# A change to a kernel

A Trainium2 kernel in raw Bass. Each change is traced through the code before it is run; then its result is given, and at the end why.

## The inputs

The reference program's inputs, by name, type and shape:

~~~text
x: float32 [6250, 128]
src: int32 [200000]
dst: int32 [200000]
L0_gnn_w: float32 [256, 128]
L0_gnn_a: float32 [128, 1]
L1_gnn_W: float32 [128, 128]
L1_gnn_A_left: float32 [4, 32, 1]
L1_gnn_A_right: float32 [4, 32, 1]
L1_gnn_residual_projection: float32 [128, 128]
~~~

## The kernel

This version passes the check below. Parts that the changes do not touch are left out, as marked.

~~~python
from contextlib import ExitStack
import concourse.bass as bass
from concourse import mybir
F32 = mybir.dt.float32
BF16 = mybir.dt.bfloat16
I32 = mybir.dt.int32
U32 = mybir.dt.uint32
ALU = mybir.AluOpType
ACT = mybir.ActivationFunctionType
AX = mybir.AxisListType
RMAX = bass.bass_isa.ReduceOp.max
P = 128
C = 128
# ... lines 14 to 53 left out
    def link(self, ins):
        self.wait(self.mark(ins))
NBK = 49
PAIRS = 25
SCORE_COLS = 32
GX = 7
# ... lines 60 to 78 left out
def bin_windows(nc, k, PQ, rows, wide_rows, src_rows, X, x, src, dst, e0):
    NB, RING, E = NBK, 3, dst.shape[0]
    LANE_G, BLK_G, SUB_B, SUB_T, SPREADS = 8, 7, 7, 6, 4
    HALF, LATE = W_T // 2, 8
    EARLY = W_T - LATE
    SAME, FIRST, SECOND = 37 * W_T, FIRST_WINDOWS, 4
    F32R = mybir.dt.float32r
    with Stage(nc) as ctx:
        def sb(name, shape, dt=F32):
            return ctx.enter_context(nc.sbuf_tensor(f"bin_{name}", shape, dt))
# ... lines 89 to 124 left out
        with nc.Block() as block:
# ... lines 126 to 151 left out
            def _(dve):
# ... lines 153 to 166 left out
                def find(n):
                    if n >= RING:
                        dve.wait_ge(s["base"], n - RING + 1)
                        dve.wait_ge(s["payload"], n - RING + 1)
# ... lines 171 to 237 left out
            def _(pe):
# ... lines 239 to 295 left out
                def project(n):
                    pe.wait_ge(s["x_in_sbuf"], n + 1)
                    if n >= 2:
                        pe.wait_ge(s["low"], n - 1)
                    nc.tensor.matmul(prod[:, n % 2, 0:2 * C], xt[:, n % 2, :], k.w0, start=True, stop=False, skip_group_check=True
                                     ).then_inc(s["product"], 1)
                def take_off(n):
                    if n == 0:
                        pe.wait_ge(s["const"], 1)
                    pe.wait_ge(s["high"], n + 1)
# ... lines 306 to 322 left out
            def _(act):
                def spread_key(n):
# ... lines 325 to 335 left out
                    nc.scalar.copy(key_b, k.key[:, n, :].unsqueeze(2).to_broadcast([P, W_T, HALF])).then_inc(s["key_spread"], 1)
                def take_base(n):
# ... lines 338 to 340 left out
                    nc.scalar.copy(base_sum[:], base_ps).then_inc(s["base_summed"], 1)
# ... lines 342 to 359 left out
                def take_raw(n):
# ... lines 361 to 366 left out
                    nc.scalar.copy(raw[:, n % 2, :], slots_ps).then_inc(s["raw"], 1)
                def take_bytes(n):
# ... lines 369 to 372 left out
                    nc.scalar.copy(as_bytes[0:2 * NB, n % 2, :], turned).then_inc(s["bytes"], 1)
                def take_x(n):
# ... lines 375 to 377 left out
                    nc.scalar.copy(xt[:, n % 2, :], xps).then_inc(s["x_in_sbuf"], 1)
                def take_high(n):
                    act.wait_ge(s["product"], n + 1)
                    nc.scalar.copy(PQ[:, n, 0, :], prod[:, n % 2, 0:2 * C]).then_inc(s["high"], 1)
                def take_low(n):
                    act.wait_ge(s["rest"], n + 1)
                    nc.scalar.copy(PQ[:, n, 1, :], prod[:, n % 2, 0:2 * C]).then_inc(s["low"], 1)
# ... lines 385 to 409 left out
def score_edges(nc, k, PQ, rows, e0, den_out, flag, edges):
    NB, PER = NBK, 13
    R = PAIRS * PER
    HOTS, EARLY, RING, LANES = 3, 3, 4, 3
# ... lines 414 to 421 left out
    with Stage(nc) as ctx:
        def sb(name, shape, dt=F32):
            return ctx.enter_context(nc.sbuf_tensor(f"sc_{name}", shape, dt))
# ... lines 425 to 434 left out
        hot = sb("onehot", [P, HOTS, 4, 2, 2, P], F32R)
# ... lines 436 to 486 left out
        with nc.Block() as block:
            @block.sync
            def _(sp):
                for pair in range(PAIRS):
# ... lines 491 to 493 left out
                    for j in range(2 if pair == 0 else 0, 6):
                        if pair >= 1 or j >= 2:
                            used = last_group_step(pair, j - 2) if j >= 2 else last_group_step(pair - 1, j + 4)
                            sp.wait_ge(s["hot"], used + 1)
                            sp.wait_ge(s["away"], late_steps(used + 1))
                        load_score_rows(sp, k, rows, pair, j, 8, got[:, j % 2], loaded[j % 2])
                    if pair >= 1:
                        sp.wait_ge(s["hot"], last_group_step(pair - 1, 6) + 1)
                    load_score_rows(sp, k, rows, pair, 6, 1, last_got[:], last_loaded)
            @block.vector
            def _(dve):
                ch = Chain(dve, s["chain"])
                def make(r):
# ... lines 507 to 511 left out
                    nc.vector.tensor_scalar(hot[:, r % HOTS, 0:early, :, 0:nw, :], bytes_of(r)[:, 0:early, :, 0:nw, :],
                                            k.part1[:, 0:1], None, ALU.is_equal).then_inc(s["hot"], 1)
# ... lines 514 to 528 left out
                def take_low(pair):
                    nw = 2 if pair < PAIRS - 1 else 1
                    dve.wait_ge(s["part_middle"], pair + 1)
                    nc.vector.tensor_tensor(ep[:, pair % 2, 0:nw, :, 2], rest[:, 0:nw], ep[:, pair % 2, 0:nw, :, 1], ALU.subtract
                                            ).then_inc(s["parts"], 1)
                def lane_hot(pair, i):
                    c = pair * DEN + i
                    o, b0 = den_items(pair)[i]
                    if c >= LANES:
                        dve.wait_ge(s["added"], c - LANES + 1)
                    if i == 0:
                        dve.wait_ge(s["staged"], pair + 1)
# ... lines 541 to 559 left out
                for r in range(LAST):
# ... lines 561 to 575 left out
                    for pair in due("low", r):
# ... lines 577 to 583 left out
            def _(pe):
                def gather(r):
                    pair, step, b0, w, nw = of(r)
                    pe.wait_ge(s["hot"], r + 1)
# ... lines 588 to 590 left out
                    for u in range(0, w, 2):
# ... lines 592 to 594 left out
                        for b in range(u, u + v):
                            for q in range(2):
                                nc.tensor.matmul(z[:, b, 0:nw, :], PQ[:, b0 + b, q, 0:C], hot[:, r % HOTS, b, 0, 0:nw, :],
                                                 start=(b == u and q == 0), stop=False)
                        for n in range(nw):
                            for q in range(2):
                                ins = nc.tensor.matmul(z[:, u:u + v, n, :], PQ[:, 2 * pair + n, q, C:2 * C], hot[:, r % HOTS, u:u + v, 1, n, :],
                                                       start=False, stop=(n == nw - 1 and q == 1))
                    ins.then_inc(s["z"], 1)
                def dot(pair, j):
# ... lines 605 to 607 left out
                    for q in range(4 if j < 6 else 1):
                        zu = zl[:, (steps_of(pair) + 2 * j + q // 2) % RING, q % 2 * 512:(q % 2 + 1) * 512].rearrange("p (b n l) -> p b n l", n=2, l=P)
# ... lines 610 to 621 left out
                def add(pair, i):
# ... lines 623 to 631 left out
                    ins.then_inc(s["added"], 1)
# ... lines 633 to 652 left out
            def _(act):
                def make(r):
# ... lines 655 to 664 left out
                    nc.scalar.activation(hot[:, r % HOTS, EARLY, :, 0:nw, :], away[:, :, 0:nw, :], ACT.Relu,
                                         bias=k.one_col[:, 0:1], scale=-1.0).then_inc(s["late_hot"], 1)
                def positive(r):
                    pair, step, b0, w, nw = of(r)
                    act.wait_ge(s["z"], r + 1)
                    if r >= RING:
                        of_pair, of_step = divmod(r - RING, PER)
                        act.wait_ge(s["dotted"], group_of(of_pair, of_step // 2) + 1)
                    z = zps[:, r % 2].rearrange("p (b n l) -> p b n l", n=2, l=P)[:, 0:w, 0:nw, :]
                    y = zl[:, r % RING].rearrange("p (b n l) -> p b n l", n=2, l=P)[:, 0:w, 0:nw, :]
                    nc.scalar.activation(y, z, ACT.Relu, scale=1.0 - ALPHA).then_inc(s["positive"], 1)
                def keep(pair):
# ... lines 677 to 679 left out
                    nc.scalar.copy(dots[:], dps[:, pair % 2, :]).then_inc(s["kept"], 1)
                def exponent(pair):
                    act.wait_ge(s["turned"], pair + 1)
                    for o in range(2 if pair < PAIRS - 1 else 1):
                        t = tps[:].rearrange("p (u o) r -> p u o r", o=2)
                        for u in range(2):
                            nc.scalar.activation(
                                e0[:, 2 * pair + o, u:48:2].rearrange("p (j q) -> p j q", q=4),
                                t[:, u, o, :].rearrange("p (q j) -> p j q", j=SCORE_COLS)[:, 0:6, :], ACT.Exp)
                        ins = nc.scalar.activation(e0[:, 2 * pair + o, 48:49], t[:, 0, o, 6:7], ACT.Exp)
                    ins.then_inc(s["exp"], 1)
                def take_high(pair):
                    n0, nw = 2 * pair, (2 if pair < PAIRS - 1 else 1)
                    act.wait_ge(s["exp"], pair + 1)
                    if pair >= 2:
                        act.wait_ge(s["added"], (pair - 1) * DEN)
                    nc.scalar.copy(ep[:, pair % 2, 0:nw, :, 0], e0[:, n0:n0 + nw, 0:NB]).then_inc(s["part_high"], 1)
                def take_middle(pair):
                    nw = 2 if pair < PAIRS - 1 else 1
                    act.wait_ge(s["part_rest"], pair + 1)
                    nc.scalar.copy(ep[:, pair % 2, 0:nw, :, 1], rest[:, 0:nw]).then_inc(s["part_middle"], 1)
                def stage(pair):
# ... lines 702 to 704 left out
                    nc.scalar.copy(lane_pairs[:, pair % 2, 0:nw], k.SL[:, 0, 2 * pair:2 * pair + nw, 0:NB].unsqueeze(3)
                                   .to_broadcast([P, nw, NB, 2])).then_inc(s["staged"], 1)
                act.wait_ge(s["const"], 1)
                make(0)
                for r in range(LAST):
# ... lines 710 to 719 left out
                    for pair in due("high", r):
                        take_high(pair)
                    for pair in due("middle", r):
                        take_middle(pair)
def compare_lanes(nc, k, out, lanes):
    pairs = [P, GX, P // 2, 2]
    return nc.vector.tensor_tensor(out.rearrange("p i (u v) -> p i u v", v=2),
                                   k.iota_b[:].rearrange("p (u v) -> p u v", v=2).unsqueeze(1).to_broadcast(pairs),
                                   lanes.unsqueeze(2).to_broadcast(pairs), ALU.is_equal)
# ... lines 729 to 735 stand in the diff
        def sb(name, shape, dt=F32):
            return ctx.enter_context(nc.sbuf_tensor(f"l0_{name}", shape, dt))
        def ps(name, shape, dt=F32):
# ... lines 739 to 745 stand in the diff
        hot = sb("src_onehot", [P, RING, GX, P], BF16)
# ... lines 747 to 753 stand in the diff
            return slice(c * GX, (c + 1) * GX)
        def wait_scaled(eng, c):
            late = len([i for i in BY_SCALAR if i <= c])
            if c in BY_SCALAR:
                eng.wait_ge(s["scaled_late"], late)
            else:
                eng.wait_ge(s["scaled"], c + 1 - late)
        with nc.Block() as block:
            @block.sync
            def _(sp):
                for u in range(R):
                    n, g = divmod(u, PER)
                    if u >= LOADS:
                        sp.wait_ge(s["hot"], u - LOADS + 1)
                    sp.dma_start(got[:, u % LOADS], src_rows[n, g * GX:(g + 1) * GX].rearrange("b l -> (b l)").partition_broadcast(P)
                                 ).then_inc(loaded[u % LOADS], 16)
            @block.vector
            def _(dve):
# ... lines 772 to 775 left out
                def part_rest(c):
                    wait_scaled(dve, c)
                    dve.wait_ge(s["part_high"], c + 1)
                    nc.vector.tensor_tensor(xs[:, chunk(c), :], xs[:, chunk(c), :], parts[:, chunk(c), 0, :], ALU.subtract
                                            ).then_inc(s["part_rest"], 1)
                def part_low(c):
                    dve.wait_ge(s["part_middle"], c + 1)
                    nc.vector.tensor_tensor(parts[:, chunk(c), 2, :], xs[:, chunk(c), :], parts[:, chunk(c), 1, :], ALU.subtract
                                            ).then_inc(s["part_low"], 1)
                def make(u):
                    dve.wait_ge(loaded[u % LOADS], 16 * (u // LOADS + 1))
                    if u >= RING:
                        dve.wait_ge(s["gathered"], u - RING + 1)
                    nc.vector.tensor_scalar(hot[:, u % RING].rearrange("p i l -> p (i l)"), got[:, u % LOADS], k.part1[:, 0:1],
                                            None, ALU.is_equal).then_inc(s["hot"], 1)
                def weigh(t):
                    n, g = divmod(t, PER)
# ... lines 793 to 800 stand in the diff
                    nc.vector.tensor_tensor(halves[:, t % KEPT, :, 1, :], msg[:, t % KEPT, 0:SPLIT], halves[:, t % KEPT, :, 0, :],
                                            ALU.subtract).then_inc(s["low"], 1)
                def take(n):
                    dve.wait_ge(s["added"], (n + 1) * PER)
                    nc.vector.tensor_tensor(X[:, n, :], X[:, n, :], acc[:, n % 2, 0:C], ALU.add).then_inc(s["taken"], 1)
                def take_rest(n):
                    dve.wait_ge(s["taken"], n + 1)
# ... lines 808 to 821 stand in the diff
                ch.link(nc.vector.tensor_scalar(den, den, 1.1754944e-38, None, ALU.max))
                ch.link(nc.vector.reciprocal(rden[:], den))
                scale(0)
                scale(1)
                part_rest(0)
                for t in range(-3, R + 1):
                    c = t + 4
                    if c + 1 < PER and c + 1 not in BY_SCALAR:
                        scale(c + 1)
                    if c < PER:
                        part_rest(c)
                    if c - 1 < PER:
# ... lines 834 to 864 stand in the diff
            def _(pe):
                def gather(t):
                    n, g = divmod(t, PER)
                    pe.wait_ge(s["hot"], t + 1)
                    if n == 0:
                        pe.wait_ge(s["part_low"], g + 1)
                    if t >= 2:
                        pe.wait_ge(s["messages"], t - 1)
                        pe.wait_ge(s["late_messages"], t - 1)
                    for i in range(GX):
                        for q in range(3):
                            ins = nc.tensor.matmul(gps[:, t % 2, i * P:(i + 1) * P], hot[:, t % RING, i, :],
                                                   parts[:, g * GX + i, q, :], start=(q == 0), stop=(q == 2))
                    ins.then_inc(s["gathered"], 1)
                def add_up(t):
# ... lines 880 to 885 stand in the diff
                        nc.tensor.matmul(acc[:, n % 2, 0:C], lane_wide[:, t % KEPT, i, :].bitcast(F32), msg[:, t % KEPT, i, :],
                                         start=(g == 0 and i == SPLIT), stop=False, skip_group_check=True)
                    pe.wait_ge(s["low"], t + 1)
                    for i in range(SPLIT):
                        last = g == PER - 1 and i == SPLIT - 1
                        ins = nc.tensor.matmul(acc[:, n % 2, 0:2 * C], lane_wide[:, t % KEPT, i, :],
                                               halves[:, t % KEPT, i].rearrange("p h c -> p (h c)"), start=False, stop=last,
                                               skip_group_check=True)
                    ins.then_inc(s["added"], 1)
# ... lines 895 to 900 left out
            def _(act):
# ... lines 902 to 904 left out
                    ins.then_inc(s["scaled_late"], 1)
                def part_high(c):
                    wait_scaled(act, c)
                    nc.scalar.copy(parts[:, chunk(c), 0, :], xs[:, chunk(c), :]).then_inc(s["part_high"], 1)
                def part_middle(c):
                    act.wait_ge(s["part_rest"], c + 1)
                    nc.scalar.copy(parts[:, chunk(c), 1, :], xs[:, chunk(c), :]).then_inc(s["part_middle"], 1)
                def weigh_late(t):
                    n, g = divmod(t, PER)
# ... lines 914 to 929 stand in the diff
                    nc.scalar.copy(lane_pairs[:, n % 2], k.SL[:, 1, n, 0:NB].unsqueeze(2).to_broadcast([P, NB, 2])
                                   ).then_inc(s["staged"], 1)
                stage(0)
                act.wait_ge(s["chain"], 2)
                part_high(0)
                scale(2)
                part_high(1)
                part_middle(0)
                part_high(2)
                part_middle(1)
                part_high(3)
                part_middle(2)
                for t in range(R):
                    c = t + 4
                    if c < PER:
                        if c in BY_SCALAR:
                            scale(c)
                        part_high(c)
# ... lines 948 to 953 stand in the diff
def rows_ahead(S):
    return S[:, 10:45, :].rearrange("p b c -> p (b c)").bitcast(BF16).rearrange("p (u a x) -> p u a x", u=AHEAD_1, a=2)
def place_of_rows(k, got, S, u):
    if u < LOADS_1:
        return got[:, u], k.rows_loaded[u], 16
    if u < LOADS_1 + AHEAD_1:
        return rows_ahead(S)[:, u - LOADS_1], k.rows_ahead[u - LOADS_1], 16
    turn, slot = divmod(u - LOADS_1 - AHEAD_1, LOADS_1)
    return got[:, slot], k.rows_loaded[slot], 16 * (turn + 2)
# ... lines 963 to 967 left out
def norm_and_project(nc, k, X, mean_var, hp, R, got, S, wide_rows):
    NB, PER = NBK, 3
    HW, W = C + 2 * HEADS, 2 * C + 2 * HEADS
    G = -(-NB // PER)
    with Stage(nc) as ctx:
        def sb(name, shape, dt=F32):
            return ctx.enter_context(nc.sbuf_tensor(f"np_{name}", shape, dt))
        def ps(name, shape):
            return ctx.enter_context(nc.psum_tensor(f"np_{name}", shape, F32))
        s = {n: ctx.semaphore("np_" + n) for n in (
            "chain", "deviation", "normed", "turned", "turned_in_sbuf", "product", "high", "kept", "rest", "middle", "low")}
# ... lines 979 to 987 left out
        with nc.Block() as block:
# ... lines 989 to 993 left out
            def _(dve):
                ch = Chain(dve, s["chain"])
                def norm(g):
                    for b in range(g * PER, g * PER + count(g)):
                        ins = nc.vector.tensor_scalar(X[:, b, :], X[:, b, :], mean_var[:, b, 0:1], rstd[:, b:b + 1], ALU.subtract, ALU.mult)
                    ins.then_inc(s["normed"], 1)
                def take_rest(g):
                    dve.wait_ge(s["high"], g + 1)
                    if g >= 2:
                        dve.wait_ge(s["low"], g - 1)
                    nc.vector.tensor_tensor(rest[:, g % 2, 0:count(g), :], product(g), hp[:, blocks(g), 0, :], ALU.subtract
                                            ).then_inc(s["rest"], 1)
                def take_low(g):
                    dve.wait_ge(s["middle"], g + 1)
                    nc.vector.tensor_tensor(hp[:, blocks(g), 2, :], rest[:, g % 2, 0:count(g), :], hp[:, blocks(g), 1, :],
                                            ALU.subtract).then_inc(s["low"], 1)
                ch.link(nc.vector.tensor_scalar(dev[:], mean_var[:, :, 1], LN_EPS, None, ALU.add))
# ... lines 1011 to 1047 left out
            def _(act):
                def take_turned(g):
# ... lines 1050 to 1052 left out
                    nc.scalar.copy(xt[:, g % 2, 0:count(g), :], tps[:, g % 2, 0:count(g) * C].rearrange("p (i c) -> p i c", c=C)
                                   ).then_inc(s["turned_in_sbuf"], 1)
                def take_high(g):
                    act.wait_ge(s["product"], g + 1)
                    nc.scalar.copy(hp[:, blocks(g), 0, :], product(g)).then_inc(s["high"], 1)
                def keep(g):
                    nc.scalar.copy(R[:, blocks(g), :], rps[:, g % 2, 0:count(g) * C].rearrange("p (i c) -> p i c", c=C)
                                   ).then_inc(s["kept"], 1)
                def take_middle(g):
                    act.wait_ge(s["rest"], g + 1)
                    nc.scalar.copy(hp[:, blocks(g), 1, :], rest[:, g % 2, 0:count(g), :]).then_inc(s["middle"], 1)
# ... lines 1064 to 1072 left out
def layer1(nc, k, hp, got, wide_rows, spare, X, S, den4):
    NB, PER, AHEAD = NBK, NBK // GX, 9
    R = NB * PER
    RING = AHEAD + 2
    CW, HP, FIRST = C + HEADS, 3 * HEADS, 28
    SPLIT, F32R = 3, mybir.dt.float32r
    with Stage(nc) as ctx:
        def sb(name, shape, dt=F32):
            return ctx.enter_context(nc.sbuf_tensor(f"l1_{name}", shape, dt))
        def ps(name, shape, dt=F32):
            return ctx.enter_context(nc.psum_tensor(f"l1_{name}", shape, dt))
        s = {n: ctx.semaphore("l1_" + n) for n in (
            "chain", "const", "hot", "scored", "absent", "first_read", "last_read", "first_lifted", "last_lifted", "top", "all", "negated", "exp", "staged", "lane", "lane_wide", "gathered",
            "messages", "last_message", "weights", "high", "low", "added", "taken", "summed")}
        hot = sb("onehot", [P, RING + 2, GX, P], BF16)
        src_hot, dst_hot = hot[:, 0:2], hot[:, 2:]
# ... lines 1089 to 1092 left out
        lane, lane_wide = sb("lane", [P, 2, GX, P], BF16), sb("lane_wide", [P, 2, GX, P], F32R)
        halves, lows = sb("message_halves", [P, 2, SPLIT, 2, CW], F32R), sb("low_sums", [P, 2, CW])
        msg = spare[:, 0:2 * GX * CW].rearrange("p (h i c) -> p h i c", h=2, c=CW)
        gps = ps("gathered", [P, 2, 1024])
        sps = ps("scores", [P, 2, 512])
        acc = ps("acc", [P, 2, 512])
        with nc.Block() as block:
            @block.sync
            def _(sp):
                for u in range(LOADS_1 + AHEAD_1, R):
                    turn = (u - LOADS_1 - AHEAD_1) // LOADS_1
                    sp.wait_ge(s["hot"], u - LOADS_1 + 1 if turn else u - LOADS_1 - AHEAD_1 + 1)
                    load_rows(sp, k, got, S, wide_rows, u)
            @block.vector
            def _(dve):
                ch = Chain(dve, s["chain"])
                def make(u):
                    rows, arrived, count = place_of_rows(k, got, S, u)
                    dve.wait_ge(arrived, count)
                    if u >= RING:
                        dve.wait_ge(s["gathered"], u - RING + 1)
                    if u >= 2:
                        dve.wait_ge(s["scored"], u - 1)
                    at, to = u % 2, 2 + u % RING
                    nc.vector.tensor_scalar(hot[:, at:to + 1:to - at].rearrange("p a i l -> p a (i l)"), rows,
                                            k.part1[:, 0:1], None, ALU.is_equal).then_inc(s["hot"], 1)
# ... lines 1119 to 1147 left out
                def weigh(t):
                    b, g = divmod(t, PER)
                    dve.wait_ge(s["gathered"], t + 1)
                    if g == 0:
                        dve.wait_ge(s["exp"], b + 1)
                    if t >= 2:
                        dve.wait_ge(s["added"], t - 1)
                    w = GX - 1
                    nc.vector.tensor_tensor(
                        msg[:, t % 2, 0:w, 0:C].rearrange("p i (e d) -> p i e d", e=HEADS),
                        gps[:, t % 2, 0:w * P].rearrange("p (i e d) -> p i e d", i=w, e=HEADS),
                        weight[:, b % 2, g * GX:g * GX + w, :].unsqueeze(3).to_broadcast([P, w, HEADS, D]), ALU.mult
                    ).then_inc(s["messages"], 1)
                def take_low(t):
                    dve.wait_ge(s["high"], t + 1)
                    nc.vector.tensor_tensor(halves[:, t % 2, :, 1, :], msg[:, t % 2, 0:SPLIT, :], halves[:, t % 2, :, 0, :],
                                            ALU.subtract).then_inc(s["low"], 1)
                def find_lanes(t):
                    b, g = divmod(t, PER)
                    dve.wait_ge(s["staged"], b + 1)
                    if t >= 2:
                        dve.wait_ge(s["lane_wide"], t - 1)
                    compare_lanes(nc, k, lane[:, t % 2], win[:, b % 2, g * GX:(g + 1) * GX, :]).then_inc(s["lane"], 1)
# ... lines 1171 to 1191 left out
                dve.wait_ge(s["taken"], NB)
# ... lines 1193 to 1195 left out
            def _(pool):
                def add_low(b):
                    pool.wait_ge(s["taken"], b + 1)
                    nc.gpsimd.tensor_tensor(S[:, b, :], S[:, b, :], lows[:, b % 2, 0:C], ALU.add)
                    nc.gpsimd.tensor_tensor(den4[:, b, :], den4[:, b, :], lows[:, b % 2, C:CW], ALU.add).then_inc(s["summed"], 1)
# ... lines 1201 to 1208 left out
            def _(pe):
# ... lines 1210 to 1213 left out
                def add_scores(u):
# ... lines 1215 to 1224 left out
                    pe.wait_ge(s["hot"], u + 1)
# ... lines 1226 to 1234 left out
                def gather(t):
# ... lines 1236 to 1242 left out
                    ins.then_inc(s["gathered"], 1)
                def add_up(t):
                    b, g = divmod(t, PER)
                    pe.wait_ge(s["messages"], t + 1)
                    pe.wait_ge(s["weights"], t + 1)
                    pe.wait_ge(s["lane_wide"], t + 1)
                    if g == 0 and b >= 2:
                        pe.wait_ge(s["taken"], b - 1)
# ... lines 1251 to 1255 left out
                    pe.wait_ge(s["low"], t + 1)
# ... lines 1257 to 1261 left out
                    ins.then_inc(s["added"], 1)
# ... lines 1263 to 1271 left out
            def _(act):
                def stage(b):
                    if b >= 2:
                        act.wait_ge(s["lane"], (b - 1) * PER)
                    nc.scalar.copy(win[:, b % 2], k.SL[:, 0, 0:NB, b].unsqueeze(2).to_broadcast([P, NB, 2])).then_inc(s["staged"], 1)
# ... lines 1277 to 1291 left out
                def copy_weights(t):
# ... lines 1293 to 1295 left out
                    if t >= 2:
                        act.wait_ge(s["added"], t - 1)
                    nc.scalar.copy(msg[:, t % 2, :, C:CW], weight[:, b % 2, g * GX:(g + 1) * GX, :]).then_inc(s["weights"], 1)
                def widen(t):
                    act.wait_ge(s["lane"], t + 1)
                    nc.scalar.copy(lane_wide[:, t % 2], lane[:, t % 2]).then_inc(s["lane_wide"], 1)
                def take_high(t):
                    act.wait_ge(s["messages"], t + 1)
                    act.wait_ge(s["weights"], t + 1)
                    nc.scalar.copy(halves[:, t % 2, :, 0, :], msg[:, t % 2, 0:SPLIT, :]).then_inc(s["high"], 1)
# ... lines 1306 to 1312 left out
                def take(b):
                    act.wait_ge(s["added"], (b + 1) * PER)
                    if b >= 2:
                        act.wait_ge(s["summed"], b - 1)
                    nc.scalar.copy(lows[:, b % 2, :], acc[:, b % 2, CW:2 * CW])
                    nc.scalar.copy(S[:, b, :], acc[:, b % 2, 0:C])
                    nc.scalar.copy(den4[:, b, :], acc[:, b % 2, C:CW]).then_inc(s["taken"], 1)
# ... lines 1320 to 1347 left out
        def sb(name, shape, dt=F32):
            return ctx.enter_context(nc.sbuf_tensor(f"{tag}_{name}", shape, dt))
# ... lines 1350 to 1396 left out
def general_project(nc, k, g, name, X, weights, stores):
    width = weights.shape[1]
    tag = f"{g.tag}_{name}"
    with Stage(nc) as ctx:
# ... lines 1401 to 1404 left out
        picked, turned, xt_ok, mul, staged, stored = (pair(n) for n in (
            "picked", "turned_ok", "turned_in_sbuf", "product", "staged", "stored"))
        PER = 16 * len(stores)
        with nc.Block() as block:
# ... lines 1409 to 1416 left out
            def _(pe):
# ... lines 1418 to 1420 left out
                with pe.Fori(0, k.NI // 2) as it:
                    for h in range(2):
# ... lines 1423 to 1426 left out
                        pe.wait_ge(staged[h], it + 1)
# ... lines 1428 to 1430 left out
            def _(act):
                for h in range(2):
                    act.sem_inc(xt_ok[h], 1)
                    act.sem_inc(staged[h], 1)
                with act.Fori(0, k.NI // 2) as it:
                    for h in range(2):
                        act.wait_ge(turned[h], it + 2)
                        act.wait_ge(mul[h], it + 1)
                        nc.scalar.copy(xt[:, h, :], g.bank_a[:, h, 0:C]).then_inc(xt_ok[h], 1)
                        act.wait_ge(mul[h], it + 2)
                        nc.scalar.copy(stage[:, h, :], g.bank_b[:, h, 0:width]).then_inc(staged[h], 1)
                        act.wait_ge(staged[h], it + 2)
# ... lines 1443 to 1445 left out
def general_scores(nc, k, g, tab_a, tab_b, width, combine, steps):
    with Stage(nc) as ctx:
        def pair(n):
            return [ctx.semaphore(f"{g.tag}_score_{n}{h}") for h in range(2)]
        idx_ready, gathered, used = (pair(n) for n in ("indices", "gathered", "used"))
        chain = ctx.semaphore(f"{g.tag}_score_chain")
        PER = 16 * 2 * G
        with nc.Block() as block:
# ... lines 1454 to 1462 left out
            def _(pool):
                with pool.Fori(0, g.ITERS) as it:
                    for h in range(2):
# ... lines 1466 to 1468 left out
                        for q in range(G):
                            for rows, idx, tab in ((g.ga, g.idx_a, tab_a), (g.gb, g.idx_b, tab_b)):
# ... lines 1471 to 1473 left out
                                ).then_inc(gathered[h], 16)
            @block.vector
            def _(dve):
# ... lines 1477 to 1479 left out
                with dve.Fori(0, g.ITERS) as it:
                    ch.enter(it)
                    for h in range(2):
                        dve.wait_ge(gathered[h], (it + 1) * PER)
# ... lines 1484 to 1486 left out
def general_denominators(nc, k, g, weight, heads, prepare_weights, den):
    HI, K = k.NI, 4
    L, W = g.T // (2 * K), heads * HI
    with Stage(nc) as ctx:
        def sb(name, shape, dt=F32):
            return ctx.enter_context(nc.sbuf_tensor(f"{g.tag}_den_{name}", shape, dt))
# ... lines 1493 to 1498 left out
        hot, taken = ([sem(f"{n}{h}") for h in range(2)] for n in ("onehot", "taken"))
        with nc.Block() as block:
# ... lines 1501 to 1504 left out
            def _(dve):
# ... lines 1506 to 1512 left out
                for h in range(2):
                    dve.sem_inc(hot[h], 1)
                with dve.Fori(0, L) as it:
                    ch.enter(it)
                    for h in range(2):
                        t0 = it * (2 * K) + h * K
                        dve.wait_ge(taken[h], it + 1)
                        dve.wait_ge(hot[1 - h], it + h + 1)
# ... lines 1521 to 1531 left out
                        ins.then_inc(hot[h], 1)
# ... lines 1533 to 1536 left out
            def _(pe):
                pe.wait_ge(zeros, 1)
                nc.tensor.matmul(g.bank_c[:, 0:W], k.ones[:], zero[:], start=True, stop=False).then_inc(opened, 1)
                for h in range(2):
                    pe.sem_inc(taken[h], 1)
                with pe.Fori(0, L) as it:
                    for h in range(2):
                        pe.wait_ge(hot[h], it + 2)
# ... lines 1545 to 1547 left out
                        ins.then_inc(taken[h], 1)
                nc.tensor.matmul(g.bank_c[:, 0:W], k.ones[:], zero[:], start=False, stop=True).then_inc(closed, 1)
def general_sums(nc, k, g, table, pick, key, weigh, S, R):
    with Stage(nc) as ctx:
        def sb(name, shape, dt=F32):
            return ctx.enter_context(nc.sbuf_tensor(f"{g.tag}_sum_{name}", shape, dt))
# ... lines 1554 to 1558 left out
        idx_ready, gathered, msg_ready, diag_ready, rows_ready, same_ready, summed, out_ready = (pair(n) for n in (
# ... lines 1560 to 1562 left out
        PER, STEPS = 16 * G, 7
# ... lines 1564 to 1566 left out
        with nc.Block() as block:
            @block.scalar
            def _(act):
                for h in range(2):
                    act.sem_inc(out_ready[h], 1)
                with act.Fori(0, g.ITERS) as it:
# ... lines 1573 to 1576 left out
                    for h in range(2):
                        act.wait_ge(summed[h], it + 2)
                        for c in range(COPIES):
                            act.wait_ge(scattered[c], it * (16 * SPI) + 16)
                        nc.scalar.copy(g.gb[0:EP, h], sums).then_inc(out_ready[h], 1)
            @block.gpsimd
            def _(pool):
                for c in range(COPIES):
                    pool.dma_start(g.accs[c][g.NP:g.NP + P], k.S_zero[:, 0, :]).then_inc(scattered[c], 16)
                with pool.Fori(0, g.ITERS) as it:
                    for h in range(2):
# ... lines 1588 to 1590 left out
                        for q in range(G):
# ... lines 1592 to 1594 left out
                            ).then_inc(gathered[h], 16)
# ... lines 1596 to 1610 left out
            def _(dve):
# ... lines 1612 to 1615 left out
                with dve.Fori(0, g.ITERS) as it:
                    ch.enter(it)
                    for h in range(2):
# ... lines 1619 to 1626 left out
                        dve.wait_ge(summed[1 - h], it + h + 1)
# ... lines 1628 to 1640 left out
                        dve.wait_ge(gathered[h], (it + 1) * PER)
                        weigh(g.wk3[0:EP], g.ga[0:EP, h], t0).then_inc(msg_ready[h], 1)
                    ch.leave(g.ITERS)
            @block.tensor
            def _(pe):
                for h in range(2):
                    pe.sem_inc(summed[h], 1)
                with pe.Fori(0, g.ITERS) as it:
                    for h in range(2):
# ... lines 1650 to 1662 left out
                        ins.then_inc(summed[h], 1)
        first, others, added = sem("first_loaded"), sem("others_loaded"), sem("added")
        with nc.Block() as block:
            @block.sync
            def _(sp):
                sp.dma_start(S[:], g.blocks(g.accs[0])).then_inc(first, 16)
                for c in range(1, COPIES):
                    if c > 1:
                        sp.wait_ge(added, c - 1)
# ... lines 1672 to 1674 left out
            def _(dve):
                dve.wait_ge(first, 16)
                for c in range(1, COPIES):
                    dve.wait_ge(others, 16 * c)
                    nc.vector.tensor_tensor(S[:], S[:], R[:], ALU.add).then_inc(added, 1)
                    dve.wait_ge(added, c)
def general_layer0(nc, k, src, dst, X, a0, S, R, e0):
    e = e0[:].rearrange("p a b -> p (a b)")
    with Stage(nc) as ctx:
# ... lines 1684 to 1711 left out
        def weigh(dest, rows, t0):
            return nc.vector.tensor_tensor(dest, rows, e[0:EP, bass.ds(t0, G)].unsqueeze(2).to_broadcast([EP, G, C]),
                                           ALU.mult)
        general_sums(nc, k, g, xs_tab, g.src, g.dst, weigh, S, R)
def general_layer1(nc, k, src, dst, X, S, R, den4):
    with Stage(nc) as ctx:
# ... lines 1718 to 1745 left out
        def weigh(dest, rows, t0):
            w = s1[0:EP, bass.ds(t0, G), :].rearrange("p g h -> p (g h)").unsqueeze(2).to_broadcast([EP, G * HEADS, D])
            return nc.vector.tensor_tensor(dest.rearrange("p g (h d) -> p (g h) d", h=HEADS),
                                           rows.rearrange("p g (h d) -> p (g h) d", h=HEADS), w, ALU.mult)
# ... lines 1750 to 1768 left out
def load_and_place(nc, k, sb, X, x, src, dst, w0, a0, w1, a_left, a_right, w_res):
    N, E = x.shape[0], dst.shape[0]
# ... lines 1771 to 1780 left out
    with Stage(nc) as ctx:
# ... lines 1782 to 1786 left out
        with nc.Block() as block:
# ... lines 1788 to 1811 left out
            def _(dve):
# ... lines 1813 to 1841 left out
                dve.wait_ge(s["summed"], 1)
# ... lines 1843 to 1855 left out
            def _(pe):
                pe.wait_ge(s["counted"], 1)
                nc.tensor.matmul(wpsum[:, 0:NW], k.ones[0:SAMPLED, :], count[0:SAMPLED, :], start=True, stop=True).then_inc(s["summed"], 1)
# ... lines 1859 to 1865 left out
    NB = k.NI
# ... lines 1867 to 1877 left out
    NB = k.NI
# ... lines 1879 to 1913 left out
def elu_and_norm(nc, k, X, S, R, den4, eps, out):
    NB, PER, BANKS, N = NBK, 4, 8, out.shape[0]
    G = -(-NB // PER)
    BATCHES = ((0, 4), (4, 8), (8, G))
    BY_VECTOR = (10, 11, 12)
    with Stage(nc) as ctx:
        def sb(name, shape, dt=F32):
            return ctx.enter_context(nc.sbuf_tensor(f"fin_{name}", shape, dt))
# ... lines 1922 to 1924 left out
        stats = sb("stats", [P, NB, 6])
        twice, apart, squares = sb("twice_mean", [P, NB]), sb("apart", [P, NB]), sb("squares", [P, NB])
# ... lines 1927 to 1938 left out
        def wait_normed(eng, g):
            if g in BY_VECTOR:
                eng.wait_ge(s["normed_dve"], len([i for i in BY_VECTOR if i <= g]))
            else:
                eng.wait_ge(s["normed_act"], g + 1 - len([i for i in BY_VECTOR if i <= g]))
        with nc.Block() as block:
# ... lines 1945 to 1955 left out
            def _(dve):
# ... lines 1957 to 1961 left out
                def add_residual(g):
                    dve.wait_ge(s["divided"], g + 1)
                    nc.vector.tensor_tensor(flat(S, g), flat(S, g), flat(R, g), ALU.add).then_inc(s["summed"], 1)
# ... lines 1965 to 1971 left out
                def measure(g):
                    if g < BANKS:
                        dve.wait_ge(s["added"], g + 1)
# ... lines 1975 to 1978 left out
                    ins.then_inc(s["stats"], 1)
                def variance(j):
                    b = batch(j)
                    dve.wait_ge(s["stats"], BATCHES[j][1])
                    nc.vector.tensor_tensor(apart[:, b], stats[:, b, 1], stats[:, b, 4], ALU.subtract).then_inc(s["chain"], 1)
# ... lines 1984 to 2092 left out
def gnn_program(nc, x, src, dst, w0, a0, w1, a_left, a_right, w_res, out):
    N, E = x.shape[0], src.shape[0]
# ... lines 2095 to 2098 left out
    with Stage(nc) as ctx:
        def sb(name, shape, dt=F32):
            return ctx.enter_context(nc.sbuf_tensor(name, shape, dt))
        X = sb("X", [P, k.NI, C])
# ... lines 2103 to 2111 left out
        k.stored = [ctx.semaphore(f"rows_stored{h}") for h in range(2)]
# ... lines 2113 to 2120 left out
        e0 = sb("e0", [P, k.NI, k.NI])
# ... lines 2122 to 2128 left out
        rows = nc.dram_tensor("edge_rows", (PAIRS, 2 * NBK, 2, P), mybir.dt.uint8, kind="Internal").ap()
# ... lines 2130 to 2143 left out
        mean_var = sb("mean_var", [P, NBK, 2])
        S, R, den4 = sb("S", [P, k.NI, C]), sb("R", [P, k.NI, C]), sb("den4", [P, k.NI, HEADS])
# ... lines 2146 to 2181 left out
~~~

## The check

Each version is built for the chip and then run in the instruction-level simulator with its race detector on. The run must end, and the outputs must be finite and agree with the reference within bounds. A version can fail by a data race, a semaphore race, a deadlock, NaN or inf, wrong values, a read of memory that it has not written, or a refusal by the build. The simulator fills memory that was never written with NaN and refuses most reads of bytes that still belong to an earlier tile.

## Change 1, to the kernel above

~~~diff
--- before.py
+++ after.py
@@ -729,7 +729,7 @@
 def layer0_sums(nc, k, parts, xs, den, src_rows, e0, X, S, mean_var):
     NB, PER = NBK, NBK // GX
     R = NB * PER
-    RING, LOADS, KEPT, SPLIT, BY_VECTOR, BANK = 4, 5, 3, 5, 2, 4
+    RING, LOADS, KEPT, SPLIT, BANK, WIDENED = 4, 5, 3, 5, 4, 4
     BY_SCALAR = (2, 4, 6)
     F32R = mybir.dt.float32r
     with Stage(nc) as ctx:
@@ -739,7 +739,7 @@
             return ctx.enter_context(nc.psum_tensor(f"l0_{name}", shape, dt))
         s = {n: ctx.semaphore("l0_" + n) for n in (
             "chain", "scaled", "scaled_late", "part_high", "part_rest", "part_middle", "part_low",
-            "hot", "staged", "lane", "lane_wide", "gathered", "messages", "late_messages", "high", "low", "added", "taken", "summed", "stats")}
+            "hot", "staged", "lane", "lane_wide", "gathered", "messages", "late_messages", "high", "low", "late_wide", "added", "taken", "summed")}
         loaded = [ctx.semaphore(f"l0_loaded{h}") for h in range(LOADS)]
         rden = sb("rden", [P, k.NI])
         got = sb("got", [P, LOADS, GX * P], BF16)
@@ -747,7 +747,7 @@
         lane, lane_wide = sb("lane", [P, KEPT, GX, P], BF16), sb("lane_wide", [P, KEPT, GX, P], F32R)
         lane_pairs = sb("lane_pairs", [P, 2, NB, 2], BF16)
         msg, halves = sb("messages", [P, KEPT, GX, C]), sb("message_halves", [P, KEPT, SPLIT, 2, C], F32R)
-        stats = sb("stats", [P, 2, 6])
+        stats, apart = sb("stats", [P, NB, 6]), sb("apart", [P, NB])
         gps = ps("gathered", [P, 2, 1024])
         acc = ps("acc", [P, 2, 512])
         def chunk(c):
@@ -793,8 +793,8 @@
                     dve.wait_ge(s["gathered"], t + 1)
                     if t >= KEPT:
                         dve.wait_ge(s["low"], t - KEPT + 1)
-                    nc.vector.tensor_tensor(msg[:, t % KEPT, 0:BY_VECTOR], gps[:, t % 2, 0:BY_VECTOR * P].rearrange("p (i c) -> p i c", i=BY_VECTOR),
-                                            e0[:, n, g * GX:g * GX + BY_VECTOR].unsqueeze(2).to_broadcast([P, BY_VECTOR, C]), ALU.mult
+                    nc.vector.tensor_tensor(msg[:, t % KEPT, 0:BANK], gps[:, t % 2, 0:BANK * P].rearrange("p (i c) -> p i c", i=BANK),
+                                            e0[:, n, g * GX:g * GX + BANK].unsqueeze(2).to_broadcast([P, BANK, C]), ALU.mult
                                             ).then_inc(s["messages"], 1)
                 def take_low(t):
                     dve.wait_ge(s["high"], t + 1)
@@ -808,14 +808,22 @@
                     nc.vector.tensor_tensor(X[:, n, :], X[:, n, :], acc[:, n % 2, C:2 * C], ALU.add).then_inc(s["summed"], 1)
                 def measure(n):
                     dve.wait_ge(s["summed"], n + 1)
-                    nc.vector.bn_stats(stats[:, n % 2, :], X[:, n, :]).then_inc(s["stats"], 1)
-                def average(n):
-                    dve.wait_ge(s["stats"], n + 1)
-                    nc.vector.bn_aggr(mean_var[:, n, :], stats[:, n % 2, :])
+                    nc.vector.bn_stats(stats[:, n, :], X[:, n, :])
+                def average():
+                    even, odd = stats[:, :, 0:3], stats[:, :, 3:6]
+                    ch.link(nc.vector.tensor_tensor(mean_var[:, :, 0], even[:, :, 1], odd[:, :, 1], ALU.add))
+                    ch.link(nc.vector.tensor_tensor(apart[:], even[:, :, 1], odd[:, :, 1], ALU.subtract))
+                    nc.vector.tensor_tensor(stats[:, :, 0], even[:, :, 2], odd[:, :, 2], ALU.add)
+                    ch.link(nc.vector.tensor_tensor(apart[:], apart[:], apart[:], ALU.mult))
+                    nc.vector.tensor_scalar(mean_var[:, :, 0], mean_var[:, :, 0], 0.5, None, ALU.mult)
+                    ch.link(nc.vector.scalar_tensor_tensor(out=apart[:], in0=apart[:], scalar=C / 4.0, in1=stats[:, :, 0], op0=ALU.mult,
+                                                           op1=ALU.add))
+                    nc.vector.tensor_scalar(mean_var[:, :, 1], apart[:], 1.0 / C, None, ALU.mult)
                 def find_lanes(t):
                     n, g = divmod(t, PER)
                     if t >= KEPT:
                         dve.wait_ge(s["lane_wide"], t - KEPT + 1)
+                        dve.wait_ge(s["late_wide"], t - KEPT + 1)
                     if g == 0:
                         dve.wait_ge(s["staged"], n + 1)
                     compare_lanes(nc, k, lane[:, t % KEPT], lane_pairs[:, n % 2, g * GX:(g + 1) * GX, :]).then_inc(s["lane"], 1)
@@ -834,31 +842,29 @@
                         part_low(c - 1)
                     if t + 3 < R:
                         make(t + 3)
-                    if 0 <= t < R:
-                        weigh(t)
                     if t >= 1:
                         take_low(t - 1)
                     if 0 <= t + 1 < R:
                         find_lanes(t + 1)
+                    if 0 <= t < R:
+                        weigh(t)
                     if t >= PER and t % PER == 2:
                         take(t // PER - 1)
                     if t >= PER and t % PER == 3:
                         take_rest(t // PER - 1)
                     if t >= PER and t % PER == 4:
                         measure(t // PER - 1)
-                    if t >= PER and t % PER == 5:
-                        average(t // PER - 1)
                 take(NB - 1)
                 take_rest(NB - 1)
                 measure(NB - 1)
-                average(NB - 1)
+                average()
             @block.gpsimd
             def _(pool):
                 def widen(t):
                     pool.wait_ge(s["lane"], t + 1)
                     if t >= KEPT:
                         pool.wait_ge(s["added"], t - KEPT + 1)
-                    nc.gpsimd.tensor_copy(lane_wide[:, t % KEPT], lane[:, t % KEPT]).then_inc(s["lane_wide"], 1)
+                    nc.gpsimd.tensor_copy(lane_wide[:, t % KEPT, 0:WIDENED], lane[:, t % KEPT, 0:WIDENED]).then_inc(s["lane_wide"], 1)
                 for t in range(R):
                     widen(t)
             @block.tensor
@@ -880,6 +886,7 @@
                     n, g = divmod(t, PER)
                     pe.wait_ge(s["late_messages"], t + 1)
                     pe.wait_ge(s["lane_wide"], t + 1)
+                    pe.wait_ge(s["late_wide"], t + 1)
                     if g == 0 and n >= 2:
                         pe.wait_ge(s["summed"], n - 1)
                     for i in range(SPLIT, GX):
@@ -914,16 +921,20 @@
                     act.wait_ge(s["gathered"], t + 1)
                     if t >= KEPT:
                         act.wait_ge(s["added"], t - KEPT + 1)
-                    for i in (*range(BANK, GX), *range(BY_VECTOR, BANK)):
-                        if i == BY_VECTOR:
-                            act.wait_ge(s["messages"], t + 1)
+                    for i in range(BANK, GX):
                         b = g * GX + i
                         ins = nc.scalar.activation(msg[:, t % KEPT, i, :], gps[:, t % 2, i * P:(i + 1) * P], ACT.Copy,
                                                    scale=e0[:, n, b:b + 1])
                     ins.then_inc(s["late_messages"], 1)
                 def take_high(t):
+                    act.wait_ge(s["messages"], t + 1)
                     act.wait_ge(s["late_messages"], t + 1)
                     nc.scalar.copy(halves[:, t % KEPT, :, 0, :], msg[:, t % KEPT, 0:SPLIT]).then_inc(s["high"], 1)
+                def widen_late(t):
+                    act.wait_ge(s["lane"], t + 1)
+                    if t >= KEPT:
+                        act.wait_ge(s["added"], t - KEPT + 1)
+                    nc.scalar.copy(lane_wide[:, t % KEPT, WIDENED:GX], lane[:, t % KEPT, WIDENED:GX]).then_inc(s["late_wide"], 1)
                 def stage(n):
                     if n >= 2:
                         act.wait_ge(s["lane"], (n - 1) * PER)
@@ -948,6 +959,7 @@
                     if c - 1 < PER:
                         part_middle(c - 1)
                     weigh_late(t)
+                    widen_late(t)
                     take_high(t)
                     if t % PER == 3 and t // PER + 1 < NB:
                         stage(t // PER + 1)
~~~

### Trace

1. Hunks in order.
 - Constants: `BY_VECTOR` goes, `WIDENED = 4` comes; `BANK = 4` stays.
 - Semaphores: `stats` removed, `late_wide` added.
 - SBUF: `stats` grows to `[P, NB, 6]`; `apart` `[P, NB]` is new.
 - DVE `weigh`: items 0:4 of `msg`, read from `gps` columns 0:512.
 - DVE `measure`: writes `stats[:, n, :]`, no increment. `average()`: one batch of seven instructions over all blocks.
 - DVE `find_lanes`: extra wait on `late_wide`.
 - DVE loop: `weigh(t)` moves behind `take_low(t - 1)` and `find_lanes(t + 1)`; per-block `average` calls go.
 - Pool `widen`: items 0:4 only.
 - PE `add_up`: extra wait on `late_wide`.
 - ACT `weigh_late`: items 4..6 only. `take_high`: extra wait on `messages`. New `widen_late` for items 4..6, called before `take_high`.

2. PSUM banks. `gps` holds 1024 fp32 per half, which is two 2 KiB banks. Items 0..3 occupy columns 0:512, the first bank; items 4..6 occupy 512:896, the second. DVE reads only the first and ACT only the second, so their reads cannot collide. PE reuses a half in `gather(t)` after `s["messages"], t - 1` and `s["late_messages"], t - 1`. At t=2 both must be 1, so both readers of half 0 are done. This closes.

3. `msg` coverage and reuse. DVE writes 0..3 and ACT writes 4..6, all seven items. `take_high(t)` reads 0:5 after both `messages` and `late_messages` reach t+1; the second wait covers ACT reading its own item 4. `take_low(t)` follows `high`. PE reads items 5 and 6 after `late_messages`, both by ACT. For slot reuse at t=3, `weigh(3)` waits `low >= 1`; low 1 follows high 1, so both earlier readers of items 0..3 are done. `weigh_late(3)` waits `added >= 1`, and `add_up(0)` itself waits `low >= 1` before its last matmuls, so item 4's readers and PE's readers of 5 and 6 are done. `halves` slot 0 is rewritten by `take_high(3)` after that same ACT wait. Closed.

4. `lane` and `lane_wide`. Pool writes items 0..3, ACT writes 4..6. Both wait `lane >= t+1` and, from t=3, `added >= t-2`. PE waits both `lane_wide` and `late_wide` to t+1 before any matmul. `find_lanes(3)` overwrites `lane` slot 0 after `lane_wide >= 1` and `late_wide >= 1`, so both readers are finished. ACT copying bf16 into an F32R SBUF tile is a plain SBUF-to-SBUF copy, the form layer 1's `widen` already takes; Pool touches no PSUM. Closed.

5. Does the reorder make a cycle? DVE at t=0: `make(3)`, `find_lanes(1)`, `weigh(0)`. ACT at t=0: `weigh_late(0)` needs `gathered` 1; `widen_late(0)` needs `lane` 1, given by `find_lanes(0)` at t=-1; `take_high(0)` needs `messages` 1 from `weigh(0)`. DVE at t=1: `take_low(0)` needs `high` 1, which is now available; then `find_lanes(2)`, `weigh(1)`. `weigh(1)` needs `gather(1)`, which has no reuse wait before t=2. At t=3, `find_lanes(4)` waits `late_wide >= 2`, from `widen_late(1)`, which is behind ACT's earlier work for t=1 only. At t=7, `find_lanes(7)` was issued at t=6 and needs `staged` 2, issued by ACT at t=3. At t=9, `take(0)` waits `added >= 7`: `add_up(6)` needs `low` 7, from `take_low(6)` issued at t=7. At the tail, t=343, `take_low(342)` needs `high` 343 from ACT's last trip, whose `messages` come from `weigh(342)` at t=342. The PE loop's trip order is left out (lines 895 to 900), so the full PE ordering is not shown; none of the printed waits closes a cycle.

6. The statistics. Formerly `measure` ended with `.then_inc(s["stats"], 1)` and `average` began with `dve.wait_ge(s["stats"], n + 1)`. Both are gone. The new `measure(n)` is:
 `dve.wait_ge(s["summed"], n + 1)` followed by `nc.vector.bn_stats(stats[:, n, :], X[:, n, :])`.
 The wait orders the X read behind `take_rest`; it says nothing about when the `stats` write lands.

7. Arithmetic of `average`. The slices used as `even[:, :, 1]`, `odd[:, :, 1]` are columns 1 and 4, matching the two means in `variance` (`stats[:, b, 1]`, `stats[:, b, 4]`). With columns 2 and 5 as sums of squared deviations, (C/4·d² + sum)/C is d²/4 plus the within-half part, a correct population variance. All 49 blocks are written, by `measure(0)` through `measure(48)`, so nothing is unwritten in program order.

8. Inner dependencies of `average`. The sum of means is linked before the 0.5 scaling. `apart` is linked before its square, the square before `scalar_tensor_tensor`, and that before the last scaling. `stats[:, :, 0]` is written without its own mark, but the next, linked square comes after it on the DVE, whose queue the Trainium skill's PSUM page calls strict FIFO. FIFO alone is an issue statement, but page code such as `norm(g)` likewise marks only the last of several independent instructions. That item is at most a lesser doubt.

9. Is the last `bn_stats` ordered before the first reader? The tail is `measure(NB - 1)` then `average()`. The DVE stream there is: wait `summed >= 49`; `bn_stats` into `stats[:, 48, :]`; at once `tensor_tensor(mean_var[:, :, 0], even[:, :, 1], odd[:, :, 1], ALU.add)`, which reads columns 1 and 4 of block 48. `link` is `self.wait(self.mark(ins))`: it marks the given instruction and waits after it, so the first `ch.link` places its wait behind the reading add, not before it. No semaphore carries the completion of that `bn_stats`, and no other instruction stands between.

10. Could same-engine order stand in for it? The Trainium skill's VectorE page states that the DRAIN does not make a same-engine read-after-write safe: with no semaphore between two consecutive DVE ops, stale reads were measured. This pair is exactly that shape, and the freshly written block 48 is the last part of the reading pattern. The surrounding code waits on its own engine for the same reason, for example `take_rest` on `taken` and `part_high` on `scaled_late`. Nothing closes the suspicion: the write and the read are unordered on every schedule.
 Blocks 0..46 were written long before; each later `take_rest`'s completion, waited on by `measure`, comes after them, so block 48 is the sure pair.

11. Remaining places. `chain` gets increments past 2, but ACT's `act.wait_ge(s["chain"], 2)` stands at the start and DVE only adds more after a whole loop fed by ACT. `stats` and `apart` add 4,656 + 196 = 4,852 bytes per partition; the total cannot be formed from the printed lines.

12. Weighing. The division of work among DVE, ACT and Pool holds, in banks, slots and waits. What does not hold is the dropped `stats` semaphore: `average()` reads `stats[:, 48, :]` directly behind its writer on the DVE with no wait. Values might even come out right in a serial simulation, but the race detector should report two unordered accesses to SBUF. The forecast is a data race on `stats`.

Verdict before the run: it fails with a data race (chance of passing: 9 in 100).

### Result

The version failed with a data race.

~~~text
RaceCondition: Single-core race (core 0)
READ(l0_stats) without proper synchronization with prior op WRITE(l0_stats) which is DVE instruction #3090, but this READ is only synchronized with DVE instructions through #3089.
Prior Instruction I-29764 : DVE BNStats wait:S[l0_summed]>=49 out=[dt.float32@l0_stats_set+288:[[294, 128], [1, 6]]] in=[dt.float32@X_set+6144:[[6400, 128], [1, 128]]] 
Current Instruction I-29765 : DVE TensorTensor out=[dt.float32@mean_var_set:[[98, 128], [2, 49]]] in=[dt.float32@l0_stats_set+1:[[294, 128], [6, 49]], dt.float32@l0_stats_set+4:[[294, 128], [6, 49]]] op=AluOpType.add  update:S[l0_chain]++1
~~~

## Trying a fix

Step 9 found it: DVE #3090, the BNStats at offset 288 (block 48), is the unordered write, and the next `TensorTensor` reads `l0_stats` synchronized only through #3089. A repair must wait on that last `bn_stats` before `average()`; one link at the tail suffices.

~~~diff
--- before.py
+++ after.py
@@ -809,5 +809,5 @@
                 def measure(n):
                     dve.wait_ge(s["summed"], n + 1)
-                    nc.vector.bn_stats(stats[:, n, :], X[:, n, :])
+                    return nc.vector.bn_stats(stats[:, n, :], X[:, n, :])
                 def average():
                     even, odd = stats[:, :, 0:3], stats[:, :, 3:6]
@@ -857,5 +857,5 @@
                 take(NB - 1)
                 take_rest(NB - 1)
-                measure(NB - 1)
+                ch.link(measure(NB - 1))
                 average()
             @block.gpsimd
~~~

The link increments `chain` on the last `bn_stats` and waits for it before `average()` reads any block. Earlier blocks precede `take_rest` instructions already waited on. The unmarked write of `stats[:, :, 0]` is followed by a linked square, so it is covered likewise. The extra `chain` increment comes after the two that ACT counts and adds no buffer. Remaining risk lies in later readers of `mean_var` and in the statistics' values, which the first run may not have reached. Chance of passing: 88 in 100.

The patched version passed the check.

The run confirms that one wait between the last `bn_stats` and `average()` is enough for the check; the patched version was not run on a chip. The patch cures the fault: the read now starts after block 48 has landed. It gives up only the back-to-back issue of that pair at the tail. Batched statistics and the new division of work stay. The printed code shows no other place to mend.

## Why change 1 failed

The rule that decides is on the Trainium skill's VectorE page: the DRAIN does not make a same-engine read-after-write safe. Before the change, `.then_inc(s["stats"], 1)` on each `bn_stats` and `dve.wait_ge(s["stats"], n + 1)` in `average(n)` protected these lines. A chip is therefore exposed to stale statistics for the last block. The page measured other instruction pairs; this one was not run on a chip.

The trace in hindsight. The forecast was right, and step 9 decided it, with step 10 supplying the rule.

Step 11 is false: "`stats` and `apart` add 4,656 + 196 = 4,852 bytes". `stats` grows from 12 to 294 fp32 per partition, 1,128 bytes; with 196 for `apart` that is 1,324.

Step 10's "Blocks 0..46" stops one short: `measure(47)` is issued at t=340, before `take_rest(48)`, so 0..47 are covered.

Step 9 and the fix's `ch.link` rest partly on the left-out bodies of `mark` and `wait`; the message confirms that the read carries no wait. Step 5 left PE's trip order open. Its "behind ACT's earlier work for t=1 only" is false: in ACT's program `widen_late(1)` also comes after all of t=0, `take_high(0)` included, which needs `weigh(0)`; the DVE issues that at t=0, before `find_lanes(4)`, so there is still no cycle. The patched version keeps step 8's unmarked write to `stats[:, :, 0]`, and the checker accepts it.

Step 11's question about `chain` also covers the patch's added increment: it comes after a DVE wait on the two increments that ACT's wait counts, so it cannot race with that wait.

To carry over. When the semaphore between a VectorE write and a VectorE read of the same bytes is dropped, as here where per-block reductions are batched into one pass, check the last writer against the first reader: a wait ahead of the writer, or a link behind the reader, does not order that pair. A wait before the reader on the completion of the writer, or of a later VectorE compute instruction, does.
